# Filler transposes on the tensor engine around the last attention trip and the hand-over to the expert phase

A Trainium2 kernel in raw Bass, reviewed for correctness before it was run.

## The reference

~~~python
import numpy as np
import jax
import jax.numpy as jnp
def _softmax(x, axis=-1):
    return jax.nn.softmax(x, axis=axis)
def _gelu(x):
    return jax.nn.gelu(x, approximate=True)
def _silu(x):
    return jax.nn.silu(x)
def _sigmoid(x):
    return jax.nn.sigmoid(x)
def _layernorm(x, axis=-1, eps=1e-05):
    m = jnp.mean(x, axis=axis, keepdims=True)
    v = jnp.var(x, axis=axis, keepdims=True)
    return (x - m) / jnp.sqrt(v + eps)
def _scatter_add(tgt, idx, src, axis=0):
    return tgt.at[idx].add(src)
def _segment_sum(src, seg, n):
    return jax.ops.segment_sum(src, seg, n)
kernel_name = 'mk_xattn_ffn_d1_seqx_r4_1bffce'
def setup_inputs(seed: int=0):
    np.random.seed(seed)
    _w = jnp.asarray
    def _rec_inputs():
        import jax
        import jax.numpy as jnp
        _rk = jax.random.key(seed)
        x = -0.0002928 + 1 * jax.random.normal(jax.random.fold_in(_rk, 1), (16, 128, 256), jnp.float32)
        _lenS = 128 - jax.random.randint(jax.random.fold_in(_rk, 7), (16,), 0, max(1, 128 // 4) + 1, jnp.int32)
        _lenS2 = 128 - jax.random.randint(jax.random.fold_in(_rk, 8), (16,), 0, max(1, 128 // 4) + 1, jnp.int32)
        _ctx_1024P = jax.random.normal(jax.random.fold_in(_rk, 11), (16, 16, 256), jnp.float32)
        _ctx_1024c = jax.random.dirichlet(jax.random.fold_in(_rk, 511), 0.3 * jnp.ones((16,), jnp.float32), (16, 128))
        _ctx_1024t = jnp.einsum('bsk,bkd->bsd', _ctx_1024c, _ctx_1024P)
        _ctx_1024t = _ctx_1024t * jax.lax.rsqrt(jnp.mean(jnp.square(_ctx_1024t)) + 1e-12) * 0.953939
        ctx_1024 = -1.39393e-06 + 0.999914 * (_ctx_1024t + 0.3 * jax.random.normal(jax.random.fold_in(_rk, 611), (16, 128, 256), jnp.float32))
        return (x, ctx_1024)
    x, ctx_1024 = _rec_inputs()
    def _L0_xattn_setup():
        import jax, jax.numpy as jnp
        import numpy as np
        HIDDEN = 256
        HEADS = 16
        HEAD_DIM = HIDDEN // HEADS
        key = jax.random.key(seed)
        ks = jax.random.split(key, 11)
        B, S = (2, 512)
        s = 1.0 / np.sqrt(HIDDEN)
        return {'query': jax.random.normal(ks[0], (B, S, HIDDEN), jnp.float32), 'key': jax.random.normal(ks[1], (B, S, HIDDEN), jnp.float32), 'value': jax.random.normal(ks[2], (B, S, HIDDEN), jnp.float32), 'Wq': jax.random.normal(ks[3], (HIDDEN, HIDDEN), jnp.float32) * s, 'bq': jnp.zeros((HIDDEN,), jnp.float32), 'Wk': jax.random.normal(ks[4], (HIDDEN, HIDDEN), jnp.float32) * s, 'bk': jnp.zeros((HIDDEN,), jnp.float32), 'Wv': jax.random.normal(ks[5], (HIDDEN, HIDDEN), jnp.float32) * s, 'bv': jnp.zeros((HIDDEN,), jnp.float32), 'Wo': jax.random.normal(ks[6], (HIDDEN, HIDDEN), jnp.float32) * s, 'bo': jnp.zeros((HIDDEN,), jnp.float32)}
    _L0_xattn_all = _L0_xattn_setup()
    _L0_xattn_in = {k: v for k, v in _L0_xattn_all.items() if k in ('Wq', 'bq', 'Wk', 'bk', 'Wv', 'bv', 'Wo', 'bo')}
    del _L0_xattn_all
    def _L0_ffn_setup():
        import jax, jax.numpy as jnp
        import numpy as np
        B, S, H, F, E = (4, 512, 256, 1024, 8)
        key = jax.random.key(seed)
        ks = jax.random.split(key, 8)
        s = 1.0 / np.sqrt(H)
        sf = 1.0 / np.sqrt(F)
        return {'x': jax.random.normal(ks[0], (B, S, H), jnp.float32), 'wr': jax.random.uniform(ks[1], (H, E), jnp.float32, -s, s), 'br': jax.random.uniform(ks[2], (E,), jnp.float32, -s, s), 'w1': jax.random.uniform(ks[3], (E, H, F), jnp.float32, -s, s), 'b1': jax.random.uniform(ks[4], (E, F), jnp.float32, -s, s), 'w2': jax.random.uniform(ks[5], (E, F, H), jnp.float32, -sf, sf), 'b2': jax.random.uniform(ks[6], (E, H), jnp.float32, -sf, sf)}
    _L0_ffn_all = _L0_ffn_setup()
    _L0_ffn_in = {k: v for k, v in _L0_ffn_all.items() if k in ('wr', 'br', 'w1', 'b1', 'w2', 'b2')}
    del _L0_ffn_all
    return {'x': x, 'ctx_1024': ctx_1024, 'L0_xattn_Wq': _L0_xattn_in['Wq'], 'L0_xattn_bq': _L0_xattn_in['bq'], 'L0_xattn_Wk': _L0_xattn_in['Wk'], 'L0_xattn_bk': _L0_xattn_in['bk'], 'L0_xattn_Wv': _L0_xattn_in['Wv'], 'L0_xattn_bv': _L0_xattn_in['bv'], 'L0_xattn_Wo': _L0_xattn_in['Wo'], 'L0_xattn_bo': _L0_xattn_in['bo'], 'L0_ffn_wr': _L0_ffn_in['wr'], 'L0_ffn_br': _L0_ffn_in['br'], 'L0_ffn_w1': _L0_ffn_in['w1'], 'L0_ffn_b1': _L0_ffn_in['b1'], 'L0_ffn_w2': _L0_ffn_in['w2'], 'L0_ffn_b2': _L0_ffn_in['b2']}
def reference(x, ctx_1024, L0_xattn_Wq, L0_xattn_bq, L0_xattn_Wk, L0_xattn_bk, L0_xattn_Wv, L0_xattn_bv, L0_xattn_Wo, L0_xattn_bo, L0_ffn_wr, L0_ffn_br, L0_ffn_w1, L0_ffn_b1, L0_ffn_w2, L0_ffn_b2):
    import jax
    import jax.numpy as jnp
    def _L0_xattn_ref(query, key, value, Wq, bq, Wk, bk, Wv, bv, Wo, bo):
        import jax, jax.numpy as jnp
        import numpy as np
        HIDDEN = 256
        HEADS = 16
        HEAD_DIM = HIDDEN // HEADS
        B, S, _ = query.shape
        Q = query @ Wq.T + bq
        K = key @ Wk.T + bk
        V = value @ Wv.T + bv
        Q = Q.reshape(B, S, HEADS, HEAD_DIM).transpose(0, 2, 1, 3)
        K = K.reshape(B, S, HEADS, HEAD_DIM).transpose(0, 2, 1, 3)
        V = V.reshape(B, S, HEADS, HEAD_DIM).transpose(0, 2, 1, 3)
        scale = jnp.sqrt(jnp.float32(HEAD_DIM))
        energy = jnp.einsum('bhqd,bhkd->bhqk', Q, K) / scale
        attn = jax.nn.softmax(energy, axis=-1)
        x = jnp.einsum('bhqk,bhkd->bhqd', attn, V)
        x = x.transpose(0, 2, 1, 3).reshape(B, S, HIDDEN)
        return x @ Wo.T + bo
    def _L0_ffn_ref(x, wr, br, w1, b1, w2, b2):
        import jax, jax.numpy as jnp
        import numpy as np
        B, S, H, F, E = (4, 512, 256, 1024, 8)
        scores = jnp.einsum('bsh,he->bse', x, wr) + br
        expert_id = jnp.argmax(scores, axis=-1)
        h = jnp.einsum('bsh,ehf->ebsf', x, w1) + b1[:, None, None, :]
        h = jax.nn.gelu(h, approximate=False)
        y = jnp.einsum('ebsf,efh->ebsh', h, w2) + b2[:, None, None, :]
        one_hot = jax.nn.one_hot(expert_id, E, dtype=x.dtype)
        out = jnp.einsum('ebsh,bse->bsh', y, one_hot)
        return out
    x = x + _L0_xattn_ref(_layernorm(x, axis=-1), ctx_1024, ctx_1024, L0_xattn_Wq, L0_xattn_bq, L0_xattn_Wk, L0_xattn_bk, L0_xattn_Wv, L0_xattn_bv, L0_xattn_Wo, L0_xattn_bo)
    x = x + _L0_ffn_ref(_layernorm(x, axis=-1), L0_ffn_wr, L0_ffn_br, L0_ffn_w1, L0_ffn_b1, L0_ffn_w2, L0_ffn_b2)
    return x
_drawn_inputs = setup_inputs
def setup_inputs(seed=0):
    import zlib
    import numpy as np
    out = dict(_drawn_inputs(seed))
    spreads = {'L0_xattn_bq': (0.0, 0.1),
     'L0_xattn_bk': (0.0, 0.8),
     'L0_xattn_bv': (0.0, 0.1),
     'L0_xattn_bo': (0.0, 0.1)}
    factors = {'L0_ffn_b1': 5.143, 'L0_ffn_b2': 3.612}
    for name, (base, spread) in spreads.items():
        noise = np.random.default_rng([zlib.crc32(name.encode()), seed]).standard_normal(out[name].shape)
        drawn = base * np.exp(spread * noise) if base else spread * noise
        out[name] = jnp.asarray(drawn.astype(out[name].dtype))
    for name, factor in factors.items():
        out[name] = (out[name] * factor).astype(out[name].dtype)
    return out
~~~

## The kernel before

This version passed the check below.

Parts that the change does not touch are left out, as marked.

~~~python
from contextlib import ExitStack
import concourse.bass as bass
from concourse import mybir
ALU = mybir.AluOpType
ACT = mybir.ActivationFunctionType
AX_X = mybir.AxisListType.X
F32 = mybir.dt.float32
F16 = mybir.dt.float16
BF16 = mybir.dt.bfloat16
I32 = mybir.dt.int32
def cross_attention_moe_kernel(nc, x, ctxT, wqT, bqT, wkT, bkT, wvT, bv, woT, bo, wr, br, w1, b1T, w2, b2, out):
    NB, S, D = x.shape
    P = 128
    KC = D // P
    HEADS = 16
    HD = D // HEADS
    HG = P // HD
    E, _, F = w1.shape
    FC = F // P
    NTOK = NB * S
    TILES = NTOK // P
    SLOTS = (NTOK + E * (P - 1)) // P
    SLOTS_W = SLOTS + SLOTS % 2
    EPS = 1e-5
    SCALE = float(HD) ** -0.5
    OUT_OF_BOUNDS = 2 * NTOK
    Y_RING = 3
    STRIP = 32
    STRIPS = P // STRIP
    PAIR = STRIP // HD
    RECORDS = 3
    AHEAD = 6
    FIRST = 10
    EARLY = 3
    LATE = SLOTS - EARLY
    WARM = 20
    assert FIRST * P - E * (P - 1) > (EARLY - 1) * P
    assert S == P and D == KC * P and E * TILES == P
    with ExitStack() as ctx:
        def sb(name, shape, dt=F32):
            return ctx.enter_context(nc.sbuf_tensor(name, shape, dt))
        def psum(name, shape, dt=F32):
            return ctx.enter_context(nc.psum_tensor(name, shape, dt))
        def sem(name):
            return ctx.enter_context(nc.semaphore(name))
# ... lines 46 to 62 left out
        br_sb = sb("br_sb", [P, E])
        ident = sb("ident", [P, P])
        before = sb("before", [P, P], F16)
        ones = sb("ones", [P, P], F16)
# ... lines 67 to 117 left out
        PAD = E
# ... lines 119 to 137 left out
        scatter_i = sb("scatter_i", [P, SLOTS_W], I32)
        banks = [psum(f"bank{i}", [P, 512]) for i in range(8)]
        S_BANK, U_BANK, K_BANK, M_BANK, V_BANK = banks[0:4], banks[4], banks[5], banks[6], banks[7]
        H_BANK, Y_BANK = (banks[0:2], banks[4:6]), banks[2:4]
        records = nc.dram_tensor("records", [NTOK, 2 * D], F32).ap()
        names = """consts_pool masks_done wq_in wk_in wv_in wo_in wr_in bias_in w2_in b2_in bv_in bk_in bq_in
# ... lines 144 to 146 left out
            onehot_done rank_ready rank_taken places_done place_hot_dve place_hot_pool chosen_done table
            table_pool rank_saved tiles_done codes_done ids_ready ids_taken gather_ready scatter_ready slots_done
            xeT_ready xeT_taken hT_ready gelu_done ye_ready ye_done
            b2_done""".split()
        sm = {n: sem(n) for n in names}
        GROUPS = ((0, 1), (1, 2), (2, 4), (4, 8), (8, 12), (12, 16))
# ... lines 153 to 159 left out
        STAGES = ((0, FIRST, FIRST), (FIRST, NB, 13))
        RANKS, IDS = (K_BANK[:, D + P:], M_BANK), (V_BANK, M_BANK)
# ... lines 162 to 221 left out
        def _(pool):
            g = nc.gpsimd
            g.memset(ident[:], 0.0)
            g.memset(minus_half[:], -0.5)
            g.iota(iota_part_i[:], pattern=[[1, 1]], base=0, channel_multiplier=1).then_inc(sm["consts_pool"], 1)
            pool.wait_ge(sm["consts_pool"], 1)
            g.affine_select(out=ident[:], in_=ident[:], compare_op=ALU.not_equal, fill=1.0, base=0,
                            pattern=[[-1, P]], channel_multiplier=1).then_inc(sm["consts_pool"], 1)
            def attention_constants():
# ... lines 231 to 360 left out
            for b in range(NB):
# ... lines 362 to 366 left out
                if b == FIRST + 5:
                    pool.wait_ge(sm["ids_taken"], 1)
                    link(g.tensor_scalar(gather_i[:, 0:EARLY], ids[:, 0:EARLY], -1.0, 0.0, ALU.add, ALU.max))
                    wait_records(FIRST)
# ... lines 371 to 392 left out
        def _(act):
# ... lines 394 to 402 left out
            def take_logits(b):
                act.wait_ge(sm["logits_ready"], b + 1)
                bank = (K_BANK if b < NB - 1 else M_BANK)[:, D:D + E]
                a.copy(logits[:, b], bank).then_inc(sm["logits_taken"], 1)
            def take_k(b):
                act.wait_ge(sm["k_ready"], b + 1)
                wait_for(act, "st_ready", b - 1)
                for c in range(KC):
                    for i in range(PAIR):
                        ins = a.activation(k_pair[:, b % 2, c, i], K_BANK[:, P * c:P * (c + 1)], ACT.Identity,
                                           scale=own[:, i:i + 1], bias=bk_pair[:, i, c:c + 1])
                ins.then_inc(sm["k_taken"], 1)
            def take_v(b):
# ... lines 416 to 418 left out
                for i in range(PAIR):
                    ins = a.copy(strips[:, :, PAIR - i], V_BANK[:, 0:D].rearrange("p (r e d) -> p r e d", e=PAIR, d=HD)[:, :, i])
                ins.then_inc(sm["v_taken"], 1)
            def take_xT(b):
# ... lines 423 to 436 left out
            def take_q(b):
# ... lines 438 to 440 left out
                for c in range(KC):
                    ins = a.activation(q_whole[:, b % 2, c], V_BANK[:, P * c:P * (c + 1)], ACT.Identity, bias=bq_sb[:, c:c + 1])
                ins.then_inc(sm["q_taken"], 1)
            act.wait_ge(sm["consts_pool"], 1)
# ... lines 445 to 464 left out
            def take_xe(s):
                act.wait_ge(sm["xeT_ready"], s + 1)
                a.copy(xeT[:, s % 2], V_BANK[:, 0:D].rearrange("p (c s) -> p c s", c=KC)).then_inc(sm["xeT_taken"], 1)
            for b in range(NB):
                if b == 1:
# ... lines 470 to 476 left out
                if b == FIRST + 5:
                    act.wait_ge(sm["ids_ready"], 1)
                    a.copy(ids[:, 0:EARLY], IDS[0][:, 0:EARLY]).then_inc(sm["ids_taken"], 1)
                if live(b + 1) and b > 0:
                    take_k(b + 1)
# ... lines 482 to 518 left out
        def _(dve):
# ... lines 520 to 593 left out
                dve.wait_ge(sm["table"], n[0])
            def choose(stage):
                lo, hi, _ = STAGES[stage]
                by_expert = [P, hi - lo, E]
                if stage == 0:
                    dve.wait_ge(sm["consts_pool"], 5)
                dve.wait_ge(sm["logits_taken"], hi)
                link(v.tensor_tensor(logits[:, lo:hi], logits[:, lo:hi], br_sb[:].unsqueeze(1).broadcast_to(by_expert), ALU.add))
                link(v.tensor_reduce(best[:, lo:hi], logits[:, lo:hi], AX_X, ALU.max))
                link(v.tensor_tensor(keyed[:, lo:hi], logits[:, lo:hi], best[:, lo:hi].unsqueeze(2).broadcast_to(by_expert),
                                     ALU.is_equal))
                link(v.tensor_tensor(keyed[:, lo:hi], keyed[:, lo:hi], rev[:].unsqueeze(1).broadcast_to(by_expert), ALU.mult))
                link(v.tensor_reduce(key[:, lo:hi], keyed[:, lo:hi], AX_X, ALU.max))
                v.tensor_tensor(onehot[:, lo:hi], keyed[:, lo:hi], key[:, lo:hi].unsqueeze(2).broadcast_to(by_expert),
                                ALU.is_equal).then_inc(sm["onehot_done"], 1)
                dve.wait_ge(sm["onehot_done"], stage + 1)
                link(v.tensor_scalar(e_code[:, lo:hi], key[:, lo:hi], -float(TILES), float(E * TILES), ALU.mult, ALU.add))
            def find_places(stage, bank):
                lo, hi, mid = STAGES[stage]
                m = hi - lo
                if stage == 0:
                    dve.wait_ge(sm["rank_saved"], 1)
                else:
                    dve.wait_ge(sm["rank_ready"], stage + 1)
                link(v.tensor_scalar(n_i[:], bank[:, m * E:(m + 1) * E], float((P - 1) * stage), None, ALU.add))
                if stage == 0:
                    link(v.tensor_scalar(n_sh[:], n_i[:], 7, None, ALU.logical_shift_right))
                    v.tensor_copy(tiles[:], n_sh[:]).then_inc(sm["tiles_done"], 1)
                v.tensor_tensor(ranked[:, lo:hi], bank[:, 0:m * E].rearrange("p (b e) -> p b e", e=E), onehot[:, lo:hi],
                                ALU.mult).then_inc(sm["rank_taken"], 1)
                dve.wait_ge(sm["rank_taken"], stage + 1)
                link(v.tensor_reduce(rank[:, lo:hi], ranked[:, lo:hi], AX_X, ALU.add))
                link(v.tensor_copy(rank_i[:, lo:hi], rank[:, lo:hi]))
                link(v.tensor_scalar(place_i[:, lo:hi], rank_i[:, lo:hi], P - 1, None, ALU.bitwise_and))
                v.tensor_copy(place[:, lo:hi], place_i[:, lo:hi]).then_inc(sm["places_done"], 1)
                link(v.tensor_scalar(tile_i[:, lo:hi], rank_i[:, lo:hi], 7, None, ALU.logical_shift_right))
                v.tensor_tensor(code[:, lo:hi], tile_i[:, lo:hi], e_code[:, lo:hi], ALU.add).then_inc(sm["codes_done"], 1)
            def place_rows(stage):
                lo, hi, mid = STAGES[stage]
                dve.wait_ge(sm["places_done"], stage + 1)
                by_place = [P, mid - lo, P]
                v.tensor_tensor(place_hot[:, lo:mid], iota_row[:].unsqueeze(1).broadcast_to(by_place),
                                place[:, lo:mid].unsqueeze(2).broadcast_to(by_place), ALU.is_equal)\
                    .then_inc(sm["place_hot_dve"], 1)
            def count_tiles(stage):
                link(v.tensor_scalar(n_sh[:], n_i[:], 7, None, ALU.logical_shift_right))
                link(v.tensor_copy(tiles[:], n_sh[:]))
                v.tensor_tensor(gap[:], used_16[:], tiles[:], ALU.subtract)
                link(v.tensor_tensor(ends[:, 0, PAD:], tiles[:], used[:, 0:E], ALU.subtract))
                for k, shift in enumerate((1, 2, 4)):
                    link(v.tensor_tensor(ends[:, k + 1, PAD:], ends[:, k, PAD:], ends[:, k, PAD - shift:PAD + E - shift], ALU.add))
            def name_slots(stage):
                first, last = ((0, EARLY), (EARLY, SLOTS))[stage]
                index, base = late_f[:], late_used[:]
                by_slot = [P, last - first, E]
                past, past_gap = passed[:, 0:last - first], passed_gap[:, 0:last - first]
                link(v.tensor_tensor(past, index.unsqueeze(2).broadcast_to(by_slot),
                                     ends[:, 3, PAD:].unsqueeze(1).broadcast_to(by_slot), ALU.is_ge))
                v.tensor_reduce(slot_e[:, first:last], past, AX_X, ALU.add)
                link(v.tensor_tensor(past_gap, past, gap[:].unsqueeze(1).broadcast_to(by_slot), ALU.mult))
                link(v.tensor_reduce(slot_sum[:, first:last], past_gap, AX_X, ALU.add))
                v.tensor_scalar(slot_e_i[:, first:last], slot_e[:, first:last], float(E - 1), None, ALU.min)\
                    .then_inc(sm["slots_done"], 1)
                link(v.tensor_tensor(slot_code[:, first:last], slot_sum[:, first:last], base, ALU.add))
            def keep_used():
                dve.wait_ge(sm["chosen_done"], 1)
                link(v.tensor_tensor(used[:, 0:E], ends[:, 3, PAD:], tiles[:], ALU.subtract))
                link(v.tensor_scalar(used[:, 0:E], used[:, 0:E], -1.0, float(EARLY), ALU.mult, ALU.add))
                link(v.scalar_tensor_tensor(out=used[:, 0:E], in0=used[:, 0:E], scalar=0.0, in1=tiles[:], op0=ALU.max, op1=ALU.min))
                link(v.tensor_scalar(used_16[:], used[:, 1:E + 1], float(TILES), None, ALU.add))
                link(v.tensor_scalar(late_f[:], slot_f[:, EARLY:SLOTS], -float(EARLY), None, ALU.add))
                link(v.tensor_scalar(late_used[:], late_f[:], used[:, 0:1], None, ALU.add))
            def choose_tokens(stage):
                _, hi, _ = STAGES[stage]
                first, last = ((0, EARLY), (EARLY, SLOTS))[stage]
                by_slot = [P, hi, last - first]
                dve.wait_ge(sm["ids_ready"], stage)
                dve.wait_ge(sm["codes_done"], stage + 1)
                link(v.tensor_tensor(hit[:, 0:hi, 0:last - first], code[:, 0:hi].unsqueeze(2).broadcast_to(by_slot),
                                     slot_code[:, first:last].unsqueeze(1).broadcast_to(by_slot), ALU.is_equal))
                v.tensor_tensor(chosen[:, 0:hi, 0:last - first], hit[:, 0:hi, 0:last - first],
                                tok1[:, 0:hi].unsqueeze(2).broadcast_to(by_slot), ALU.mult).then_inc(sm["chosen_done"], 1)
            def take_ids(bank):
                dve.wait_ge(sm["ids_ready"], 2)
                v.tensor_copy(ids[:, EARLY:SLOTS], bank[:, 0:LATE]).then_inc(sm["ids_taken"], 1)
                dve.wait_ge(sm["ids_taken"], 2)
                v.tensor_scalar(gather_i[:, EARLY:SLOTS], ids[:, EARLY:SLOTS], -1.0, 0.0, ALU.add, ALU.max)\
                    .then_inc(sm["gather_ready"], 1)
            def spread_ids(stage):
                first, last = ((0, EARLY), (EARLY, SLOTS))[stage]
                dve.wait_ge(sm["ids_taken"], stage + 1)
                link(v.tensor_scalar(ids_pad[:, first:last], ids[:, first:last], 0.0, float(OUT_OF_BOUNDS), ALU.is_equal, ALU.mult))
                v.scalar_tensor_tensor(out=scatter_i[:, first:last], in0=ids[:, first:last], scalar=-1.0,
                                       in1=ids_pad[:, first:last], op0=ALU.add, op1=ALU.add).then_inc(sm["scatter_ready"], 1)
            for b in range(NB):
                maxima(b)
                if b == 0:
                    stats_x(3)
                shift_queries(b)
                if b == 0:
                    dve.wait_ge(sm["bv_ready"], 1)
                    dve.wait_ge(sm["bias_in"], 16 * 3)
                    v.tensor_tensor(bo_all[:], U_BANK[:, 0:D], bo_sb[:], ALU.add).then_inc(sm["bo_done"], 1)
                if live(b - 1):
                    weigh(b - 1)
                if live(b + 4):
                    stats_x(b + 4)
                if b == FIRST + 2:
                    choose(0)
                if b == FIRST + 3:
                    find_places(0, early_ranks)
                if b == FIRST + 4:
                    place_rows(0)
                if live(b - 1):
                    residual(b - 1)
                    stats_x1(b - 1)
            keep_used()
            spread_ids(0)
            weigh(NB - 1)
            residual(NB - 1)
            stats_x1(NB - 1)
            with nc.vector.register("slot_expert_dve") as reg:
                def take_xe(s):
                    dve.wait_ge(sm["xeT_ready"], s + 1)
                    v.tensor_copy(xeT[:, s % 2], V_BANK[:, 0:D].rearrange("p (c s) -> p c s", c=KC))\
                        .then_inc(sm["xeT_taken"], 1)
                def add_b2(s):
                    v.reg_load(reg, slot_e_i[0:1, s:s + 1])
                    e = nc.s_assert_within(v.snap(reg), 0, E - 1)
                    dve.wait_ge(gathered_in[s], 16)
                    v.tensor_tensor(gathered[:, s, 0:D], gathered[:, s, 0:D], b2_sb[:, bass.ds(e * D, D)], ALU.add)\
                        .then_inc(sm["b2_done"], 1)
                def finish(s):
                    dve.wait_ge(sm["b2_done"], s + 1)
                    dve.wait_ge(sm["ye_ready"], s + 1)
                    if s >= Y_RING:
                        dve.wait_ge(y_out[s % Y_RING], s // Y_RING * 16)
                    v.tensor_tensor(y_sb[:, s % Y_RING], gathered[:, s, 0:D], Y_BANK[s % 2][:, 0:D], ALU.add)\
                        .then_inc(sm["ye_done"], 1)
                dve.wait_ge(sm["b2_in"], 16)
                dve.wait_ge(sm["slots_done"], 1)
                add_b2(0)
                add_b2(1)
                take_xe(2)
                choose(1)
                find_places(1, RANKS[1])
                place_rows(1)
                count_tiles(1)
                name_slots(1)
                choose_tokens(1)
                take_ids(IDS[1])
                finish(0)
                spread_ids(1)
                add_b2(2)
                finish(1)
                dve.wait_ge(sm["slots_done"], 2)
                take_xe(3)
                add_b2(3)
                finish(2)
                take_xe(4)
                for s in range(EARLY, SLOTS):
                    if s + 2 < SLOTS:
                        take_xe(s + 2)
                    if s + 1 < SLOTS:
                        add_b2(s + 1)
                    finish(s)
        @block.tensor
        def _(pe):
            t = nc.tensor
            def scores(b):
                pe.wait_ge(sm["q_taken"], b + 1)
                pe.wait_ge(sm["k_taken"], b + 1)
                wait_for(pe, "exp_done", b)
                for c in range(KC):
                    for j in range(STRIPS):
                        rows = slice(STRIP * j, STRIP * (j + 1))
                        ins = t.matmul(S_BANK[j][:, PAIR * P * c:PAIR * P * (c + 1)], q_whole[rows, b % 2, c],
                                       k_pair[rows, b % 2, c].rearrange("p i k -> p (i k)"), start=True, stop=True)
                ins.then_inc(sm["s_ready"], 1)
            def sum_probs():
                for i in range(PAIR):
                    for j in range(STRIPS):
                        ins = t.matmul(U_BANK[STRIP * j:STRIP * (j + 1), D:2 * D], ones_pair[:, i],
                                       probsT[:, j, i::PAIR], start=(i == 0), stop=(i == PAIR - 1))
                return ins
            def weigh_values(b):
                pe.wait_ge(sm["exp_done"], b + 1)
                pe.wait_ge(sm["v_taken"], b + 1)
                wait_for(pe, "x1_done", b)
                if b == 0:
                    pe.wait_ge(sm["bo_done"], 1)
                    pe.wait_ge(sm["consts_pool"], 4)
                for c in range(KC):
                    for i in range(PAIR):
                        for j in range(STRIPS):
                            two = v_pair[:, b % 2, c, j, PAIR * i:PAIR * (i + 1)].rearrange("p m d -> p (m d)")
                            t.matmul(U_BANK[STRIP * j:STRIP * (j + 1), P * c:P * (c + 1)], two, probsT[:, j, PAIR * c + i],
                                     start=(i == 0), stop=(i == PAIR - 1))
                sum_probs().then_inc(sm["av_ready"], 1)
            def route(b):
                pe.wait_ge(sm["x2T_taken"], b + 1)
                wait_for(pe, "k_taken", b + 4)
                wait_for(pe, "logits_taken", b)
                if b == 0:
                    pe.wait_ge(sm["wr_in"], 16)
                bank = (K_BANK if b < NB - 1 else M_BANK)[:, D:D + E]
                for c in range(KC):
                    ins = t.matmul(bank, x2T[:, c], wr_sb[:, c], start=(c == 0), stop=(c == KC - 1))
                ins.then_inc(sm["logits_ready"], 1)
            def project_k(b):
                if b == 0:
                    pe.wait_ge(sm["wk_in"], 16)
                pe.wait_ge(ctx_in[group_of[b]], 16)
                wait_for(pe, "k_taken", b)
                wait_for(pe, "logits_taken", b - 3)
                if b == FIRST + 4:
                    pe.wait_ge(sm["rank_saved"], 1)
                for m in range(KC):
                    for c in range(KC):
                        ins = t.matmul(K_BANK[:, P * m:P * (m + 1)], wk_sb[:, c, P * m:P * (m + 1)], ctx_all[:, b, c],
                                       start=(c == 0), stop=(c == KC - 1))
                ins.then_inc(sm["k_ready"], 1)
            def turn_peaks(b):
                pe.wait_ge(sm["max_done"], b + 1)
                wait_for(pe, "xT_taken", b + 3 if b > 0 else 2)
                wait_for(pe, "x2T_taken", b - 2)
                for c in range(KC):
                    ins = t.transpose(M_BANK[:, P * c:P * (c + 1)], peaks[:, c], ident[:])
                ins.then_inc(sm["nm_ready"], 1)
            def project_v(b):
                if b == 0:
                    pe.wait_ge(sm["wv_in"], 16)
                wait_for(pe, "q_taken", b + 1)
                for c in range(KC):
                    ins = t.matmul(V_BANK[:, 0:D], ctx_all[:, b, c], wv_sb[:, c], start=(c == 0), stop=(c == KC - 1))
                ins.then_inc(sm["v_ready"], 1)
            def turn_x(b):
                pe.wait_ge(sm["xn_done"], b + 1)
                wait_for(pe, "q2_done", b - 2 if b > 2 else b - 1)
                wait_for(pe, "xT_taken", b)
                wait_for(pe, "x2T_taken", b - 5)
                for c in range(KC):
                    ins = t.transpose(M_BANK[:, D + P * c:D + P * (c + 1)], xn[:, b % 2, P * c:P * (c + 1)], ident[:])
                ins.then_inc(sm["xT_ready"], 1)
            def shifted_scores(b):
                pe.wait_ge(sm["q2_done"], b + 1)
                for c in range(KC):
                    for i in range(PAIR):
                        for j in range(STRIPS):
                            rows = slice(STRIP * j, STRIP * (j + 1))
                            h = PAIR * c + i
                            ins = t.matmul(S_BANK[j][:, P * h:P * (h + 1)], k_pair[rows, b % 2, c, i], q_pair[rows, b % 2, i, c],
                                           start=True, stop=True)
                ins.then_inc(sm["st_ready"], 1)
            def turn_x1(b):
                pe.wait_ge(sm["xn2_done"], b + 1)
                wait_for(pe, "q2_done", b + 3)
                wait_for(pe, "xT_taken", b + 5)
                wait_for(pe, "x2T_taken", b)
                for c in range(KC):
                    ins = t.transpose(M_BANK[:, P * c:P * (c + 1)], record[:, b % RECORDS, D + P * c:D + P * (c + 1)], ident[:])
                ins.then_inc(sm["x2T_ready"], 1)
            def project_q(b):
                if b == 0:
                    pe.wait_ge(sm["wq_in"], 16)
                pe.wait_ge(sm["xT_taken"], b + 1)
                wait_for(pe, "v_taken", b)
                wait_for(pe, "q_taken", b)
                for m in range(KC):
                    for c in range(KC):
                        ins = t.matmul(V_BANK[:, P * m:P * (m + 1)], wq_sb[:, c, P * m:P * (m + 1)], xnT[:, c],
                                       start=(c == 0), stop=(c == KC - 1))
                ins.then_inc(sm["q_ready"], 1)
            def project_o(b):
                pe.wait_ge(sm["o_done"], b + 1)
                for c in range(KC):
                    ins = t.matmul(U_BANK[:, 0:D], oT[:, c], wo_sb[:, c], start=(c == 0), stop=(c == KC - 1))
                ins.then_inc(sm["y_ready"], 1)
            def project_bv():
                pe.wait_ge(sm["wo_in"], 16)
                pe.wait_ge(sm["bv_rep_done"], 1)
                for c in range(KC):
                    ins = t.matmul(U_BANK[:, 0:D], bv_rep[:, c], wo_sb[:, c], start=(c == 0), stop=(c == KC - 1))
                ins.then_inc(sm["bv_ready"], 1)
            pe.wait_ge(sm["consts_pool"], 2)
            for _ in range(WARM):
                t.transpose(V_BANK[:, 0:P], ident[:], ident[:])
            turn_x(0)
            project_k(0)
            project_q(0)
            def count_ranks(stage, bank):
                lo, hi, _ = STAGES[stage]
                m = hi - lo
                pe.wait_ge(sm["onehot_done"], stage + 1)
                t.matmul(bank[:, 0:(m + 1) * E], before[:], onehot[:, lo:hi + 1].rearrange("p b e -> p (b e)"), start=True, stop=False)
                for b in range(hi):
                    later = max(b + 1 - lo, 0)
                    ins = t.matmul(bank[:, later * E:(m + 1) * E], ones[:],
                                   onehot[:, b:b + 1].broadcast_to([P, m + 1 - later, E]), start=False, stop=(b == hi - 1))
                ins.then_inc(sm["rank_ready"], 1)
            def name_tokens(stage, bank):
                lo, hi, mid = STAGES[stage]
                first, last = ((0, EARLY), (EARLY, SLOTS))[stage]
                if stage == 0:
                    pe.wait_ge(sm["v_taken"], NB)
                else:
                    pe.wait_ge(sm["rank_taken"], 2)
                pe.wait_ge(sm["place_hot_dve"], stage + 1)
                pe.wait_ge(sm["place_hot_pool"], sum(h - m for _, h, m in STAGES[:stage + 1]))
                pe.wait_ge(sm["chosen_done"], stage + 1)
                for b in range(hi):
                    ins = t.matmul(bank[:, 0:last - first], place_hot[:, b], chosen[:, b, 0:last - first],
                                   start=(b == 0), stop=(b == hi - 1))
                ins.then_inc(sm["ids_ready"], 1)
            for b in range(NB):
                scores(b)
                if b == FIRST + 3:
                    count_ranks(0, RANKS[0])
                if live(b - 3):
                    route(b - 3)
                if b == FIRST + 5:
                    name_tokens(0, IDS[0])
                if b == 0:
                    project_v(0)
                    turn_x(1)
                if b == 1:
                    project_q(2)
                if live(b - 1):
                    weigh_values(b - 1)
                if b == 1:
                    turn_x(3)
                if live(b + 1):
                    project_k(b + 1)
                turn_peaks(b)
                if b == 0:
                    project_q(1)
                elif live(b + 1):
                    project_v(b + 1)
                shifted_scores(b)
                if b == 0:
                    project_v(1)
                if live(b + 2) and b > 0:
                    project_q(b + 2)
                if live(b - 2):
                    turn_x1(b - 2)
                if b == 0:
                    turn_x(2)
                    project_bv()
                elif live(b + 3):
                    turn_x(b + 3)
                if live(b - 1):
                    project_o(b - 1)
            route(NB - 3)
            weigh_values(NB - 1)
            def turn_xe(s):
                pe.wait_ge(gathered_in[s], 16)
                if s == 0:
                    pe.wait_ge(sm["v_taken"], NB)
                    pe.wait_ge(sm["ids_taken"], 1)
                if s > 0:
                    pe.wait_ge(sm["xeT_taken"], s)
                for c in range(KC):
                    ins = t.transpose(V_BANK[:, P * c:P * (c + 1)], gathered[:, s, D + P * c:D + P * (c + 1)], ident[:])
                ins.then_inc(sm["xeT_ready"], 1)
            def up(s, halves=(0, 1)):
                if halves[0] == 0:
                    pe.wait_ge(w1_in[s % 2], (s // 2 + 1) * 16)
                    pe.wait_ge(sm["xeT_taken"], s + 1)
                    if s >= 2:
                        pe.wait_ge(sm["gelu_done"], (s - 1) * 2)
                    if s == 1:
                        pe.wait_ge(sm["x1_done"], NB)
                        pe.wait_ge(sm["logits_taken"], NB - 1)
                for f in range(halves[0] * 4, halves[-1] * 4 + 4):
                    for c in range(KC):
                        ins = t.matmul(H_BANK[s % 2][f // 4][:, P * (f % 4):P * (f % 4 + 1)],
                                       w1_slot[:, s % 2, c, P * f:P * (f + 1)], xeT[:, s % 2, c],
                                       start=(c == 0), stop=(c == KC - 1))
                    if f % 4 == 3:
                        ins.then_inc(sm["hT_ready"], 1)
            def down(s, reg, halves=(0, 1)):
                if halves[0] == 0:
                    t.reg_load(reg, slot_e_i[0:1, s:s + 1])
                    if s >= 2:
                        pe.wait_ge(sm["ye_done"], s - 1)
                e = nc.s_assert_within(t.snap(reg), 0, E - 1)
                for c in range(halves[0] * 4, halves[-1] * 4 + 4):
                    if c % 4 == 0:
                        pe.wait_ge(sm["gelu_done"], s * 2 + (c // 4 + 1))
                    ins = t.matmul(Y_BANK[s % 2][:, 0:D], hT[:, s % 2, c],
                                   w2_flat[:, bass.ds(e * (FC * D) + c * D, D)],
                                   start=(c == 0), stop=(c == FC - 1))
                if halves[-1] == 1:
                    ins.then_inc(sm["ye_ready"], 1)
            w2_flat = w2_sb[:].rearrange("p e c d -> p (e c d)")
            with nc.tensor.register("slot_expert_0") as reg0, nc.tensor.register("slot_expert_1") as reg1:
                pe.wait_ge(sm["w2_in"], 16 * E)
                pe.wait_ge(sm["slots_done"], 1)
                turn_xe(0)
                turn_xe(1)
                up(0, (0,))
                turn_x1(NB - 2)
                project_o(NB - 1)
                up(0, (1,))
                route(NB - 2)
                turn_x1(NB - 1)
                up(1, (0,))
                route(NB - 1)
                up(1, (1,))
                turn_xe(2)
                down(0, reg0, (0,))
                pe.wait_ge(sm["logits_taken"], NB)
                count_ranks(1, RANKS[1])
                down(0, reg0, (1,))
                up(2, (0,))
                name_tokens(1, IDS[1])
                up(2, (1,))
                down(1, reg1)
                pe.wait_ge(sm["slots_done"], 2)
                down(2, reg0)
                turn_xe(3)
                up(3)
                turn_xe(4)
                for s in range(EARLY, SLOTS):
                    if s + 1 < SLOTS:
                        up(s + 1)
                    if s + 2 < SLOTS:
                        turn_xe(s + 2)
                    down(s, (reg0, reg1)[s % 2])
def kernel(x, ctx_1024, L0_xattn_Wq, L0_xattn_bq, L0_xattn_Wk, L0_xattn_bk, L0_xattn_Wv, L0_xattn_bv, L0_xattn_Wo,
           L0_xattn_bo, L0_ffn_wr, L0_ffn_br, L0_ffn_w1, L0_ffn_b1, L0_ffn_w2, L0_ffn_b2):
    import numpy as np
    import concourse.bacc as bacc
    from concourse.bass_utils import run_bass_kernel_spmd as run
    x = np.asarray(x)
    E, F = np.asarray(L0_ffn_b1).shape
    arrays = {
        "x": x,
        "ctxT": np.asarray(ctx_1024).transpose(0, 2, 1),
        "wqT": np.asarray(L0_xattn_Wq).T, "bqT": np.asarray(L0_xattn_bq).reshape(-1, 128).T,
        "wkT": np.asarray(L0_xattn_Wk).T, "bkT": np.asarray(L0_xattn_bk).reshape(-1, 128).T,
        "wvT": np.asarray(L0_xattn_Wv).T, "bv": L0_xattn_bv,
        "woT": np.asarray(L0_xattn_Wo).T, "bo": L0_xattn_bo,
        "wr": L0_ffn_wr, "br": L0_ffn_br,
        "w1": L0_ffn_w1, "b1T": np.asarray(L0_ffn_b1).reshape(E * F // 128, 128).T,
        "w2": L0_ffn_w2, "b2": np.asarray(L0_ffn_b2).reshape(-1),
    }
    arrays = {k: np.ascontiguousarray(v) for k, v in arrays.items()}
    nc = bacc.Bacc("TRN2", target_bir_lowering=False, num_devices=1)
    args = [nc.dram_tensor(f"in_{k}", v.shape, F32, kind="ExternalInput").ap() for k, v in arrays.items()]
    out = nc.dram_tensor("out", [x.shape[0] * x.shape[1], x.shape[2]], F32, kind="ExternalOutput").ap()
    cross_attention_moe_kernel(nc, *args, out)
    r = run(nc, [{f"in_{k}": v for k, v in arrays.items()}], core_ids=[0])
    return r.results[0]["out"].reshape(x.shape)
~~~

## The change

The change is meant to keep the tensor engine's clock warm where it would otherwise idle, around the last batch's maxima, shifted scores and value weighting. A helper, `keep_busy`, issues identity transposes into a PSUM bank whose contents are no longer needed. `K_BANK` is used after the last key projection. `V_BANK` is used once the early token ids have been copied out. No result is meant to change.

~~~diff
--- before.py
+++ after.py
@@ -775,8 +775,11 @@
                     for j in range(STRIPS):
                         ins = t.matmul(U_BANK[STRIP * j:STRIP * (j + 1), D:2 * D], ones_pair[:, i],
                                        probsT[:, j, i::PAIR], start=(i == 0), stop=(i == PAIR - 1))
                 return ins
+            def keep_busy(bank, turns):
+                for _ in range(turns):
+                    t.transpose(bank[:, 0:P], ident[:], ident[:])
             def weigh_values(b):
                 pe.wait_ge(sm["exp_done"], b + 1)
                 pe.wait_ge(sm["v_taken"], b + 1)
                 wait_for(pe, "x1_done", b)
@@ -923,9 +926,13 @@
                 if b == 1:
                     turn_x(3)
                 if live(b + 1):
                     project_k(b + 1)
+                if b == NB - 1:
+                    keep_busy(K_BANK, 6)
                 turn_peaks(b)
+                if b == NB - 1:
+                    keep_busy(K_BANK, 7)
                 if b == 0:
                     project_q(1)
                 elif live(b + 1):
                     project_v(b + 1)
@@ -943,9 +950,12 @@
                     turn_x(b + 3)
                 if live(b - 1):
                     project_o(b - 1)
             route(NB - 3)
+            pe.wait_ge(sm["ids_taken"], 1)
+            keep_busy(V_BANK, 8)
             weigh_values(NB - 1)
+            keep_busy(V_BANK, 8)
             def turn_xe(s):
                 pe.wait_ge(gathered_in[s], 16)
                 if s == 0:
                     pe.wait_ge(sm["v_taken"], NB)
~~~

## The check

The check is the build for the chip, then a run in the instruction-level simulator with its race detector on. The run must end, and the outputs must be finite and agree with the reference within bounds. The ways it can end:

A. it passes
B. a data race: two accesses to the same memory (SBUF, PSUM or DRAM) that nothing orders, a PSUM bank conflict among them
C. a semaphore race: a wait that different increments can meet, or an increment or clear that is not ordered with a wait and can change what the wait sees
D. deadlock or hang: instructions wait on each other for ever, whether the build finds the cycle, the simulator stops, or the run times out
E. NaN or inf turns up in an output or on the way
F. wrong values: finite, but they differ from the reference by more than the check allows
G. a read of memory that was never written or still holds another tile's data, or an access out of bounds
H. the build refuses the kernel: no space, an operand or instruction that the hardware rules do not allow, or a check of the builder such as low-precision accumulation
I. the chip stops the program with an error

## The review, before the run

Only the tensor queue changes. The new instructions read `ident` and write `bank[:, 0:P]`; nothing reads what they write. `ident` is ready: the queue waits `consts_pool` >= 2 before its warm-up transposes, which have the same form and dtype. Shapes and legality are therefore precedented.

**V_BANK, after the loop.** Besides the warm-up transposes, the users of this bank are q, v, the early ids and later `turn_xe`.
- `scores(15)` waited for `q_taken` >= 16.
- `name_tokens(0, IDS[0])` waited for `v_taken` >= 16.
- The ids are read by ACT's `a.copy(ids[:, 0:EARLY], IDS[0][:, 0:EARLY])`, and the new `pe.wait_ge(sm["ids_taken"], 1)` covers that read.
- `turn_xe(0)` writes the same bank later from the same in-order engine.

Both groups of eight are safe.

**Deadlock.** The `ids_taken` wait now comes before `weigh_values(NB - 1)`. ACT's ids copy needs `ids_ready` = 1, which PE raised earlier in trip 15. Nothing visible in that chain needs the later PE work. The second `ids_taken` increment comes from DVE after `ids_ready` = 2, which PE produces much later, so it cannot meet this wait early.

**K_BANK, trip b = 15.** The bank holds three things: keys in columns 0:256, logits in 256:264 and early ranks from 384.
- Keys: `scores(15)` waits `k_taken` >= 16, so `take_k(15)` has finished. Safe.
- Early ranks: `project_k(14)`, issued in trip 13, waits `rank_saved`. Safe.
- Logits: in trip 15 `route(b - 3)` is `route(12)`, which writes `K_BANK[:, D:D + E]` and raises `logits_ready` to 13. ACT's `take_logits(12)` then reads that bank and raises `logits_taken` to 13.

In earlier trips the next PE write to the bank is `project_k(b + 1)`, whose `wait_for(pe, "logits_taken", b - 3)` covers exactly this read. In trip 15 `project_k(16)` is not live, so that guard is gone. `keep_busy(K_BANK, 6)` stands in its place with no wait.

The other PE waits between `route(12)` and the fillers could order it indirectly:
- `name_tokens(0)` waits `v_taken` 16, `place_hot_dve` 1, `place_hot_pool` 0 and `chosen_done` 1. The stage-0 chain starts from `logits_taken` >= 10. `take_v(15)` belongs to ACT's previous trip.
- `weigh_values(14)` waits `exp_done` 15, `v_taken` 15 and `x1_done` 14. `scores(15)` had already waited for `exp_done` 15 before `route(12)`, so it says nothing about a later ACT read.
- `turn_peaks(15)`, before the group of seven, waits on `max_done`, `xT_taken` and `x2T_taken`. None of these follows `take_logits(12)`.

The first wait on `logits_taken` that covers the read is in `route(13)`, which needs `logits_taken` >= 13. It comes after the loop, behind all thirteen fillers.

The columns differ (0:128 against 256:264), so no byte is overwritten and the values should survive. The bank and all four quadrants are the same. The Trainium skill's PSUM page says a TensorE write against a ScalarE read in one bank and quadrant collides even at disjoint columns, and must be guarded by bank.

The old code follows that rule. `route` waits `k_taken`, `project_k` waits `logits_taken` and `rank_saved`, and `turn_peaks` waits `xT_taken`, all for disjoint columns. In time, ACT probably copies the eight columns while PE is still in `weigh_values(14)`. A detector that asks for ordering rather than observed overlap would still report the pair.

**Numerics and written bits.** No accumulation group is open in `K_BANK` or `V_BANK` when the fillers run. Later groups there begin with `start=True` or are transposes. The data of logits 12 is not cleared. `up(1)` still waits `logits_taken` >= 15 before it reuses `K_BANK`.

The place that deserves the least trust is `keep_busy(K_BANK, 6)` against `take_logits(12)`. The hidden ACT lines could hold an ordering, but PE has no wait that could receive it. The remaining doubt is whether the detector works per bank.

Chances: A 25%, B 69%, C 1%, D 1%, E 0.5%, F 1%, G 1%, H 0.5%, I 1%.

Forecast: B

## The result

The version failed with a data race.

~~~text
PsumBankConflict: PSUM bank conflict (core 0): PE WRITE(bank5) and the earlier Activation READ(bank5) both use PSUM bank 5, partitions 0-31, and nothing orders them: the earlier instruction is Activation instruction #238 and engine PE is only synchronized with Activation instructions through #237. Two engines may not access one 2048-byte PSUM bank within the same 32-partition quadrant at the same time, reads included and whether or not their bytes overlap (here partitions 0-127 on Activation and 0-127 on PE): the bank is one single-ported RAM per partition and the hardware does not arbitrate. On trn2 the NEFF runs to completion and NRT reports TRAINIUM_NC_ERROR_TYPE_PSUM_COLLISION (NRT_EXEC_COMPLETED_WITH_ERR, code 1004), a colliding read can return corrupted data and a colliding Activation or DVE write is mostly dropped; measured for every pairing of a PE write, an Activation read or write and a DVE read or write in one block, clean across quadrants and across banks. Order the two with a semaphore wait, or put them on different banks. (neuron-cc's scheduler fences such pairs, in a pass concourse does not run; Tile serializes the accesses to each PSUM bank.)
Prior Instruction I-1827 : ACT TensorCopy wait:S[logits_ready]>=13 out=[dt.float32@logits_set+96:[[128, 128], [1, 8]]] in=[dt.float32@bank5_set+256:[[512, 128], [1, 8]]]  update:S[logits_taken]++1
Current Instruction I-6378 :  PE Matmult out=[dt.float32@bank5_set:[[512, 128], [1, 128]]] in=[dt.float32@ident_set:[[128, 128], [1, 128]], dt.float32@ident_set:[[128, 128], [1, 128]]] start_tensor_calc=True stop_tensor_calc=True is_transpose=True tile_size=(128, 128) tile_position=(0, 0) 
~~~

## The repair

A later version passed the same check. Against the failing version:

~~~diff
--- before.py
+++ after.py
@@ -922,18 +922,19 @@
                 if b == 1:
                     project_q(2)
                 if live(b - 1):
                     weigh_values(b - 1)
                 if b == 1:
                     turn_x(3)
                 if live(b + 1):
                     project_k(b + 1)
                 if b == NB - 1:
+                    pe.wait_ge(sm["logits_taken"], NB - 3)
                     keep_busy(K_BANK, 6)
                 turn_peaks(b)
                 if b == NB - 1:
                     keep_busy(K_BANK, 7)
                 if b == 0:
                     project_q(1)
                 elif live(b + 1):
                     project_v(b + 1)
                 shifted_scores(b)
~~~

## Why

**The two instructions.** The earlier one is an ACT copy that waits on `logits_ready>=13`. It reads eight columns of bank 5 from element 256 and writes `logits` from element 96. `K_BANK` is `banks[5]`, `D` is 256, and `logits` holds `E` = 8 values per batch, so 96 / 8 = 12. `take_logits(b)` waits for `b + 1`, which also gives b = 12. The instruction is therefore the copy in `take_logits(12)`.

The later one is a PE transpose of `ident` into columns 0:128 of bank 5. Only `keep_busy(K_BANK, 6)` and `keep_busy(K_BANK, 7)` write `ident` transposes into that bank, since the warm-up and the other fillers use `V_BANK`. The message does not say which of the thirteen it is. No wait on `logits_taken` stands between `route(12)` and the six transposes of the first group, so that group is already exposed.

**How the gap arises.** In trip b = 15 PE runs `scores(15)` and then, under `if live(b - 3)`, `route(12)`. That call writes `K_BANK[:, D:D + E]` and raises `logits_ready` to 13. ACT may then read the bank at any time.

In earlier trips the next PE write to `K_BANK` is `project_k(b + 1)`. Its `wait_for(pe, "logits_taken", b - 3)`, taken for batch b + 1, asks for the copy of the logits routed in that same trip. In trip 15 there is no batch 16, so `project_k` is not called and that wait disappears. The change put new writes to the bank in its place without a wait.

What PE waits for between `route(12)` and the first group belongs to `name_tokens(0)` and `weigh_values(14)`. By the tool's account this orders PE no further than Activation instruction #237, and the read is #238. The next visible PE wait on `logits_taken` is in `route(NB - 3)`, after the loop and behind both filler groups.

The column ranges, 0:128 and 256:264, do not overlap. The message states that the rule is per bank and quadrant, with bytes irrelevant.

**The repair.** The one added line is `pe.wait_ge(sm["logits_taken"], NB - 3)`, that is `logits_taken` >= 13. Each `take_logits` adds one on completion of its copy, so the thirteenth increment is that of `take_logits(12)`. The message shows the conflicting read carrying exactly that update. PE now cannot start a filler before the read is done.

This is a real ordering and not a silenced check. `route(12)`, which feeds the copy, comes earlier in PE's own order, and the repaired version ran to its end. It also covers the group of seven, because no `route` call stands between the two groups.

The first `V_BANK` group behind `ids_taken`, and the second after `weigh_values(NB - 1)`, are unchanged in the version that passes. They have nothing to do with the fault.

**Not settled.** The ACT lines that place `take_logits` within the trip are left out, so the identity of #237 is unknown. Whether the read and a filler would actually overlap in time was not run on a chip.

## On a chip

The fault could do harm on a chip: the Trainium skill's PSUM page reports that a TensorE write overlapping a ScalarE read in one bank and quadrant raises `PSUM_COLLISION` even at disjoint columns, and that the read mostly returns wrong data. Here that could damage the logits of batch 12 and could send its tokens to the wrong expert. Whether the two overlap in time in this kernel was not run on hardware.

## The review in hindsight

The review named the fault, its place and its letter. The deciding step was the observation that "In trip 15 `project_k(16)` is not live, so that guard is gone", after finding that this guard covered the read in every earlier trip. It then looked for an indirect order through the intervening waits and found that the first wait on `logits_taken` to cover the read was in `route(13)`, behind all thirteen fillers. It also refused to let disjoint columns stand as a defence.

One step rested on less than it claimed. Of the waits in `turn_peaks(15)` it says "None of these follows `take_logits(12)`", without giving a reason. For two of them the printed PE code bears it out: PE had already waited for `xT_taken` >= 16 in `project_q(15)` and for `x2T_taken` >= 13 in `route(12)`, both before the logits were written. The code that raises `max_done` is left out, so for that wait, and so for the group of seven, the statement was an assumption. The run does not test it, because the message does not say which group it names and the repair covers both. The verdict did not need it: the group of six stands before `turn_peaks` and was open by itself.

## What to carry to other kernels

When writes to a PSUM bank are added where a loop's usual writer is skipped, find the waits which that writer carried and check that the new writes repeat them or that earlier waits already cover the same accesses. The last trips of a pipelined loop deserve this check most, since a skipped call takes its waits with it. Check every other engine's access to the whole bank, reads and writes, including small results in other columns, because collisions go by bank and 32-partition quadrant and not by bytes.
